# A change to a kernel

A Trainium2 kernel in raw Bass. Each change is traced through the code before it is run; then its result is given, and at the end why.

## The inputs

From the reference program:

~~~python
kernel_name = 'mk_xattn_ffn_d1_seqx_r4_db7af0'
~~~

The reference program's inputs, by name, type and shape:

~~~text
x: float32 [8, 256, 256]
ctx_1024: float32 [8, 77, 256]
itok_BxS_0_1023: int32 [8, 256]
itok_BxS2_0_2047: int32 [8, 77]
L0_xattn_q1_w: float32 [256, 256]
L0_xattn_q2_w: float32 [256, 256]
L0_xattn_kv1_w: float32 [512, 256]
L0_xattn_kv2_w: float32 [512, 256]
L0_xattn_proj_w: float32 [256, 256]
L0_xattn_proj_b: float32 [256]
L0_xattn_norm_w: float32 [256]
L0_xattn_lambda_1: float32 [1, 16, 1, 1]
L0_xattn_lambda_2: float32 [1, 16, 1, 1]
L0_ffn_gate_w: float32 [8, 256]
L0_ffn_gate_up_proj: float32 [8, 2048, 256]
L0_ffn_down_proj: float32 [8, 256, 1024]
~~~

## The kernel

This version passes the check below. Parts that the changes do not touch are left out, as marked.

~~~python
from contextlib import ExitStack
import numpy as np
import concourse.bass as bass
from concourse import mybir
F32 = mybir.dt.float32
BF16 = mybir.dt.bfloat16
F16 = mybir.dt.float16
I32 = mybir.dt.int32
U32 = mybir.dt.uint32
ALU = mybir.AluOpType
ACT = mybir.ActivationFunctionType
AX = mybir.AxisListType
P = 128
B, S, D = 8, 256, 256
SK = 77
H, HD = 16, 16
E, FF = 8, 1024
T = B * S
TT = T // P
TPB = S // P
KC = D // P
FC = FF // P
CAP = 512
SUB = CAP // P
NS = (2 * T + E * (CAP - 1)) // CAP
NTP = NS * SUB
CANDS = (288, 304, 320, 352, 384, 448, CAP)
NM = (T - 1) // CANDS[0]
SCALE = HD ** -0.5
VW = HD + 1
BG = B // 2
KW = BG * SK
W1N, W2N = KC * 2 * FF, FC * D
EW = 2 * (W1N + W2N)
CH = 1024
NCH = (W1N + W2N) // CH
EARLY = 4
STG = 2
ATT = [*range(EARLY * NCH), E * NCH - 2, E * NCH - 1]
LATE = [(n, half * CH // 2) for n in range(EARLY * NCH, E * NCH - 2) for half in range(2)]
LSTG = 4
UNITS = (2, 10, 1, 1, 2, 1)
NU = sum(UNITS)
FILL = [FC * s + c for s, chunks in enumerate(((3, 4, 5, 6), (3,), (1, 3, 5, 6, 7), (1, 3, 5, 6, 7), (1, 2, 3, 5, 6, 7), (1, 2, 3, 5, 6, 7))) for c in chunks]
FILL_HI = [k - 1 if k >= 2 * FC and k % FC == 1 else k for k in FILL]
JL = 4
LAST = NTP - SUB
RG = 4
def moe_attention_kernel(nc, x, ctxT, wqT, wkT, wvT, projT, proj_b, norm_w, lam1, lam2, gateT, w1, w2, out):
    ctx = ExitStack()
    with ctx:
        def sb(name, shape, dt):
            return ctx.enter_context(nc.sbuf_tensor(name, shape, dt))
        def sem(name):
            return ctx.enter_context(nc.semaphore(name))
        WE = sb("WE", [P, E, EW], BF16)
        FB = sb("FB", [P, 26624 // 2], BF16)
# ... lines 58 to 62 left out
        def carver(flat, limit):
            at = [0]
            def take(n, dt=F32, parts=P):
                size = n * (2 if dt in (BF16, F16) else 4) // 2
                size += size % 2
                v = flat[0:parts, at[0]:at[0] + size]
                at[0] += size
                assert at[0] <= limit, (at[0], limit)
                return v if dt == BF16 else v.bitcast(dt)
            return take
# ... lines 73 to 77 left out
        qst = [big(H * S, BF16).rearrange("p (h q) -> p h q", h=H) for _ in range(2)]
        kst = [big(H * 2 * SK, BF16).rearrange("p (h n) -> p h n", h=H) for _ in range(2)]
        VWP = H * VW + 16
# ... lines 81 to 113 left out
        kh = [setup(4 * KW, BF16).rearrange("p (m n) -> p m n", m=4) for _ in range(2)]
        kl = [setup(4 * KW, BF16).rearrange("p (m n) -> p m n", m=4) for _ in range(2)]
        after = carver(tail, 2 * W1N)
# ... lines 117 to 169 left out
        banks = ctx.enter_context(nc.psum_tensor("bank", [P, 8, 512], F32))
# ... lines 171 to 176 left out
        def turned_bank(n):
            return turn_bank if n < 2 * NS - 1 else bank[0]
        def y_bank(s, kc):
            return bank[4 + (KC * s + kc) % 3]
        QROWS = 3 * HD + 2
        qd = [nc.dram_tensor(f"q_parts{p}", [2, QROWS, H, S], BF16, kind="Internal").ap() for p in range(2)]
        kd = [nc.dram_tensor(f"k_parts{n}", [2, 3 * HD, H, KW], BF16, kind="Internal").ap() for n in range(2)]
        xs = nc.dram_tensor("x_parts", [T + SUB * P, 2 * D], BF16, kind="Internal").ap()
        wd = nc.dram_tensor("w_parts", [P, 2 * W2N], BF16, kind="Internal").ap()
# ... lines 186 to 196 left out
        kd_out = [sem(f"kd_out{n}") for n in range(2)]
# ... lines 198 to 203 left out
        stack0_ready = sem("stack0_ready")
        stack1_ready = sem("stack1_ready")
        xa_in = sem("xa_in")
        x1_in = sem("x1_in")
        ln1_stats = sem("ln1_stats")
        ln1_var = sem("ln1_var")
# ... lines 210 to 275 left out
        pool_step = sem("pool_step")
        kst_in = [[sem(f"kst_in{p}{half}") for half in range(2)] for p in range(2)]
# ... lines 278 to 293 left out
        PE_PLAN = (
# ... lines 295 to 299 left out
        ACT_PLAN = (
# ... lines 301 to 304 left out
        DVE_PLAN = (
            ("QL", 1, 2), ("MX", 0, 1), ("MX", 1, 1), ("DV", 0, -1), ("MX", 2, 1), ("MX", 3, 1), ("N2", 1, -2), ("LN", 0, 3), ("MX", 4, 1),
            ("MX", 5, 1), ("DV", 1, -1), ("MX", 6, 1), ("MX", 7, 1), ("P1", 0, -1), ("LC", 0, -2), ("MX", 8, 1), ("MX", 9, 1), ("MX", 10, 1),
            ("P2", 0, -1), ("MX", 11, 1), ("NEG", 0, 1), ("QL", 0, 3), ("XL", 0, -2), ("XL", 1, -2), ("P1", 1, -1), ("N2", 0, -1), ("P2", 1, -1),
            ("LC", 1, -2), ("LS", 0, 4))
        POOL_PLAN = (
            ("L", 9, -1), ("L", 10, -1), ("L", 11, -1), ("L", 0, 0), ("RM", 1, -2), ("L", 1, 0), ("L", 2, 0), ("R2", 0, -2), ("R2", 1, -2),
            ("L", 3, 0), ("RS", 0, 3), ("L", 4, 0), ("L", 5, 0), ("L", 6, 0), ("L", 7, 0), ("RS", 1, 3), ("RM", 0, -1), ("L", 8, 0))
        SP_PLAN = (
            ("QI", 1, 1), ("OX", 0, -3), ("OX", 1, -3), ("W", 2, 0), ("QOH", 0, 2), ("OO", 0, -2), ("XD", 0, -1), ("QOL", 0, 2), ("W", 0, 1),
            ("OO", 1, -2), ("QOH", 1, 2), ("QOL", 1, 2), ("XA", 0, 4), ("W", 1, 1), ("QI", 0, 2), ("SH", 0, 1))
        FIRST = {"XT": 3, "XC": 3, "Q": 3, "QH": 3, "QL": 2, "QOH": 2, "QOL": 2, "QI": 2, "LS": 3, "RS": 3, "LN": 3, "XA": 4, "SC": 1,
                 "MX": 1, "W": 0}
        SPLIT_FIRST = 2
        Z = TT - 4
        PE_END = (("X2", Z), ("DT", Z + 2), ("DT", Z + 3), ("X2", Z + 1), ("LG", Z), ("OT", Z + 2), ("PJ", Z + 2), ("OT", Z + 3), ("LG", Z + 1),
                  ("PJ", Z + 3), ("X2", Z + 2), ("X2", Z + 3), ("LG", Z + 2), ("LG", Z + 3))
        ACT_END = (("C2", Z), ("XH", Z), ("XH", Z + 1), ("SQ", Z + 2), ("OC", Z + 2), ("C2", Z + 1), ("SQ", Z + 3), ("OC", Z + 3), ("C2", Z + 2),
                   ("XH", Z + 2), ("C2", Z + 3), ("XH", Z + 3))
        DVE_END = (("N2", Z + 1), ("XL", Z), ("DV", Z + 2), ("DV", Z + 3), ("LC", Z), ("P1", Z + 2), ("P2", Z + 2), ("LC", Z + 1), ("P1", Z + 3),
                   ("P2", Z + 3), ("XL", Z + 1), ("N2", Z + 2), ("N2", Z + 3), ("XL", Z + 2), ("LC", Z + 2), ("XL", Z + 3), ("LC", Z + 3))
        END_BANK = {("X2", Z + 1): 0, ("LG", Z): 1, ("PJ", Z + 3): 0, ("LG", Z + 1): 4, ("OT", Z + 3): 6, ("X2", Z + 2): 5, ("LG", Z + 2): 2,
                    ("X2", Z + 3): 6, ("LG", Z + 3): 1}
        def bank_no(kind, n):
            return END_BANK.get((kind, n), {"OT": 5, "PJ": 7, "X2": 7, "LG": 5}[kind])
        def steps(plan, end=None):
            rest = []
            for b in range(B + 3):
                for kind, i, ahead in plan:
                    if FIRST.get(kind, 0) <= b + ahead < B:
                        if end is None or b < B:
                            yield kind, i, b + ahead
                        else:
                            rest.append((kind, TPB * (b + ahead) + i))
            assert end is None or sorted(rest) == sorted(end)
            for kind, n in end or ():
                yield kind, n % TPB, n // TPB
        def keys_written(engine):
            engine.wait_ge(kd_out[0], 16 * 4)
            engine.wait_ge(kd_again, 16 * 2)
            engine.wait_ge(kd_out[1], 16 * 6)
        def piece_of(b, w):
            n = SPLIT_FIRST + 3 * b + w
            return n if n < len(ATT) else None
        def score_group(g):
            u, t = g // 2, g % 2
            return t, range(3 * u, min(3 * u + 3, H))
        def piece(n):
            e, c = n // NCH, n % NCH
            if c < W1N // CH:
                return w1[e, :, c * CH:(c + 1) * CH], c * CH, W1N
            c -= W1N // CH
            return w2[e, :, c * CH:(c + 1) * CH], 2 * W1N + c * CH, W2N
        def parts(n):
            _, o, apart = piece(ATT[n])
            if n >= EARLY * NCH:
                return split[n % 2][:, 0, :], split[n % 2][:, 1, :]
            e = n // NCH
            return WE[:, e, o:o + CH], WE[:, e, o + apart:o + apart + CH]
        def late_parts(j):
            n, at = LATE[j]
            _, o, apart = piece(n)
            return [WE[:, n // NCH, x + at:x + at + CH // 2] for x in (o, o + apart)]
        def x2T_of(n):
            return oT if n == TT - 1 else x2T
        def gathered(c):
            return y_sb[c % 2].bitcast(BF16) if 2 <= c < 4 else xg[c % 2]
        def result_tile(c):
            return xg[c % 2].bitcast(F32) if LAST <= c < LAST + 2 else y_sb[c % 2]
        @block.sync
        def _(sp):
            def load_x(b):
                if b > 1:
                    sp.wait_ge(xn_ready, 2 * b if b > 2 else 2)
                sp.dma_start(xd if b == 1 else xa, x[b * S:(b + 1) * S, :].rearrange("(t p) n -> p t n", p=P)).then_inc(x1_in if b == 1 else xa_in, 16)
# ... lines 380 to 389 left out
            def load_piece(n):
                if n >= STG:
                    sp.wait_ge(w_lo, 4 * (n - STG + 1))
                sp.dma_start(stage[n % STG], piece(ATT[n])[0]).then_inc(stage_in[n % STG], 16)
            def park_piece(n):
                sp.wait_ge(w_lo, 4 * (n + 1))
                for i in range(2):
                    o = i * W2N + (n - EARLY * NCH) * CH
                    sp.dma_start(wd[:, o:o + CH], split[n % 2][:, i, :]).then_inc(split_out, 16)
            def load_late(j):
                n, at = LATE[j]
                if j < LSTG:
                    sp.wait_ge(pv_mm, H * B)
                elif j < LSTG + NU:
                    sp.wait_ge(diff_mm, j - LSTG + 1)
                else:
                    sp.wait_ge(late_lo, j - LSTG - NU + 1)
                if j == NU:
                    sp.wait_ge(xgt_mm, SUB)
                sp.dma_start(late_stage[j % LSTG], piece(n)[0][:, at:at + CH // 2]).then_inc(late_in[j % LSTG], 16)
            def stack_out(dst, r, parts, a, done):
                rows = dst[a, r * HD:(r + 1) * HD].rearrange("d (j half) n -> j d (half n)", half=2)
                src = parts[:, 2 * a:2 * a + 2, :].rearrange("p m n -> p (m n)")
                sp.dma_start(rows, src).then_inc(done, 16)
            def queries_out(b, a):
                if b >= 2:
                    for half in range(2):
                        sp.wait_ge(qst_in[b % 2][half], 32 * (b // 2))
                sp.wait_ge(qh_ready, 2 * b + a + 1)
                stack_out(qd[b % 2], 0, qh, a, qd_out)
                stack_out(qd[b % 2], 1, qh, a, qd_out)
            def queries_lo_out(b, a):
                sp.wait_ge(ql_ready, 2 * b + a + 1)
                stack_out(qd[b % 2], 2, ql, a, qd_out)
            def keys_in(b, half):
                heads = slice(half * H // 2, (half + 1) * H // 2)
                if b >= 2:
                    sp.wait_ge(st_mm, H * (b - 2) + (half + 1) * H // 2)
                for a in range(2):
                    n = b % BG * SK
                    sp.dma_start(kst[b % 2][64 * a:64 * a + 3 * HD, heads, a * SK:(a + 1) * SK],
                                 kd[b // BG][a, :, heads, n:n + SK]).then_inc(kst_in[b % 2][half], 16)
            def queries_in(b, half):
                heads = slice(half * H // 2, (half + 1) * H // 2)
                sp.wait_ge(qd_out, 96 * (b + 1))
                for a in range(2):
                    sp.dma_start(qst[b % 2][64 * a:64 * a + QROWS, heads, :], qd[b % 2][a, :, heads, :]).then_inc(qst_in[b % 2][half], 16)
            def shifts(b):
                sp.wait_ge(mT_ready, b + 1)
                for a in range(2):
                    sp.dma_start(qst[b % 2][64 * a + 48:64 * a + 50, :, :], mT[2 * H * a:2 * H * (a + 1), :]).then_inc(m_in, 16)
            sp.wait_ge(stack0_ready, 1)
            for p in range(2):
                for a in range(2):
                    sp.dma_start(qd[p][a, 3 * HD:QROWS, :, :].rearrange("r h q -> r (h q)"),
                                 qst[0][0:2].rearrange("p h q -> p (h q)")).then_inc(zq_out, 16)
            for n in range(STG):
                load_piece(n)
            def keys_out(n, a):
                sp.wait_ge(kh_ready, 4 * n + 2 * a + 2)
                stack_out(kd[n], 0, kh[n], a, kd_out[n])
                sp.wait_ge(kl_ready, 4 * n + 2 * a + 2)
                stack_out(kd[n], 1, kl[n], a, kd_out[n])
            for a in range(2):
                keys_out(0, a)
            for a in range(2):
                queries_out(0, a)
                queries_lo_out(0, a)
            sp.wait_ge(stack0_ready, 3)
            sp.wait_ge(zq_out, 64)
            for half in range(2):
                queries_in(0, half)
            for a in range(2):
                stack_out(kd[0], 2, kh[0], a, kd_again)
            for a in range(2):
                keys_out(1, a)
                stack_out(kd[1], 2, kh[1], a, kd_out[1])
            for a in range(2):
                queries_out(1, a)
                queries_lo_out(1, a)
            sp.wait_ge(kd_out[0], 16 * 4)
            sp.wait_ge(kd_again, 16 * 2)
            sp.wait_ge(stack1_ready, 3)
            for half in range(2):
                keys_in(1, half)
            for n in range(STG, SPLIT_FIRST + STG):
                load_piece(n)
            for half in range(2):
                queries_in(1, half)
            load_x(3)
            sp.wait_ge(zero_ready, 1)
            for i in range(SUB):
                sp.dma_start(xs[T + i * P:T + (i + 1) * P, :], o_sb[:, 0, :].bitcast(BF16)).then_inc(pads_out, 16)
                sp.dma_start(out[T + i * P:T + (i + 1) * P, :], o_sb[:, 0, :]).then_inc(pads_out, 16)
            sp.wait_ge(kd_out[1], 16 * 6)
            for kind, i, b in steps(SP_PLAN):
                r = b * S + i * P
                if kind == "QI":
                    keys_in(b, i)
                    queries_in(b, i)
# ... lines 490 to 513 left out
            def turn_tile(s, i):
                c = SUB * s + i
                sp.wait_ge(xg_in[c % 2], 16 * (c // 2))
                if s >= 2:
                    sp.wait_ge(g_mm, FC * (s - 1))
                sp.dma_start(xgT[s % 2][:, :, i * P:(i + 1) * P], xg[c % 2].rearrange("p (k f) -> p k f", k=4), transpose=True).then_inc(xg_turned[c % 2], 16)
            def park_in():
                sp.wait_ge(split_out, 64)
                sp.wait_ge(late_lo, len(LATE) - NU)
                sp.dma_start(WE[:, E - 1, 2 * W1N:EW], wd).then_inc(parked_in, 16)
# ... lines 524 to 536 left out
        def _(pool):
            pool_count = [0]
            def step(ins, n=pool_count):
                ins.then_inc(pool_step, 1)
                n[0] += 1
                pool.wait_ge(pool_step, n[0])
            step(nc.gpsimd.memset(identf[:, :], 0.0))
            nc.gpsimd.affine_select(out=identf[:, :], in_=identf[:, :], compare_op=ALU.not_equal, fill=1.0, base=0,
                                    pattern=[[-1, P]], channel_multiplier=1).then_inc(const_ready, 1)
            step(nc.gpsimd.memset(negh, -0.5))
            def lo_part(n, quarter):
                hi, lo = parts(n)
                c = slice(quarter * CH // 4, (quarter + 1) * CH // 4)
                pool.wait_ge(w_hi, n + 1)
                nc.gpsimd.tensor_tensor(lo[:, c], stage[n % STG][:, c], hi[:, c], ALU.subtract).then_inc(w_lo, 1)
            def routing_constants():
                pool.wait_ge(v_ready, B)
                keys_written(pool)
                step(nc.gpsimd.memset(r_ones, 1.0))
                nc.gpsimd.iota(r_rank, [[0, TT], [-1, E]], base=E, channel_multiplier=0, allow_small_or_imprecise_dtypes=True).then_inc(rconst_ready, 1)
                nc.gpsimd.iota(r_iota, [[1, P]], base=0, channel_multiplier=0, allow_small_or_imprecise_dtypes=True).then_inc(rconst_ready, 1)
                nc.gpsimd.iota(r_tok, [[P, TT]], base=1, channel_multiplier=1, allow_small_or_imprecise_dtypes=True).then_inc(rconst_ready, 1)
                nc.gpsimd.iota(r_pad.rearrange("p (s i) -> p s i", i=SUB), [[0, NS], [P, SUB]], base=T + 1, channel_multiplier=1, allow_small_or_imprecise_dtypes=True).then_inc(rconst_ready, 1)
                nc.gpsimd.affine_select(out=r_before, in_=r_ones, compare_op=ALU.is_gt, fill=0.0, base=0,
                                        pattern=[[1, P]], channel_multiplier=-1).then_inc(rconst_ready, 1)
                for j, size in enumerate(CANDS):
                    nc.gpsimd.iota(r_multiple[:, j, :], [[size, NM]], base=size, channel_multiplier=0, allow_small_or_imprecise_dtypes=True).then_inc(rconst_ready, 1)
                nc.gpsimd.memset(r_one8, 1.0).then_inc(rconst_ready, 1)
                step(nc.gpsimd.memset(r_reset.rearrange("p e t -> p (e t)"), 1.0))
                nc.gpsimd.memset(r_reset[:, :, 0:1], 0.0).then_inc(rconst_ready, 1)
            def add_epsilon(w, t, src, src_sem, k, mul, eps, done):
                pool.wait_ge(src_sem, k + 1)
                nc.gpsimd.tensor_scalar(veps[:, w, t:t + 1], src, mul, eps, ALU.mult, ALU.add).then_inc(done, 1)
            def inverse_root(w, t, src_sem, k, done):
                pool.wait_ge(src_sem, k + 1)
                nc.gpsimd.tensor_tensor(rstd[:, w, t:t + 1], veps[:, w, t:t + 1], negh[:, 0:1], ALU.pow).then_inc(done, 1)
            def ln1(b):
                for t in range(TPB):
                    add_epsilon(0, t, mv[:, 0, t, 1:2], ln1_stats, TPB * b + t, 1.0, 1e-5, ln1_var)
                    inverse_root(0, t, ln1_var, TPB * b + t, ln1_rstd)
            ln1(0)
            pool.wait_ge(xn_ready, TPB)
            for k in range(KC):
                pool.dma_start(pj_sb[:, k, :], projT[k * P:(k + 1) * P, :]).then_inc(smalls_in, 16)
                pool.dma_start(gate_sb[:, k, :], gateT[k * P:(k + 1) * P, :]).then_inc(smalls_in, 16)
                pool.dma_start(normw[:, k:k + 1], norm_w[k * P:(k + 1) * P, :]).then_inc(smalls_in, 16)
            pool.dma_start(bias_bc, proj_b.partition_broadcast(P)).then_inc(smalls_in, 16)
            pool.dma_start(lams[:, 0, :], lam1.partition_broadcast(P)).then_inc(smalls_in, 16)
            pool.dma_start(lams[:, 1, :], lam2.partition_broadcast(P)).then_inc(smalls_in, 16)
            ln1(1)
            nc.gpsimd.memset(qst[1].rearrange("p h q -> p (h q)").bitcast(F32), 0.0).then_inc(stack1_ready, 1)
            step(nc.gpsimd.memset(kst[1].rearrange("p h n -> p (h n)").bitcast(F32), 0.0))
            nc.gpsimd.memset(kst[1][32:64, :, 0:SK], 1.0).then_inc(stack1_ready, 1)
            nc.gpsimd.memset(kst[1][96:128, :, SK:2 * SK], 1.0).then_inc(stack1_ready, 1)
            pool.wait_ge(stack1_ready, 3)
            ln1(2)
            for n in range(SPLIT_FIRST):
                for quarter in range(4):
                    lo_part(n, quarter)
            routing_constants()
            for kind, i, b in steps(POOL_PLAN):
                if kind == "RS":
                    add_epsilon(0, i, mv[:, 0, i, 1:2], ln1_stats, TPB * b + i, 1.0, 1e-5, ln1_var)
                    inverse_root(0, i, ln1_var, TPB * b + i, ln1_rstd)
                if kind == "RM":
                    add_epsilon(2, i, sumsq[:, i:i + 1], ss_ready, TPB * b + i, 1.0 / D, 1e-6, rms_var)
                    inverse_root(2, i, rms_var, TPB * b + i, rms_ready)
                if kind == "R2":
                    add_epsilon(1, i, mv[:, 1, i, 1:2], ln2_stats, TPB * b + i, 1.0, 1e-5, ln2_var)
# ... lines 606 to 608 left out
            for i in range(TPB):
                pool.wait_ge(xm_out[i], 16 * B)
                pool.wait_ge(x2_out[i], 16 * B)
            pool.wait_ge(idx_ready, 1)
            def gather(c):
                if c in (4, 5):
                    pool.wait_ge(xgt_mm, c - 3)
                if c >= 6:
                    pool.wait_ge(xg_turned[c % 2], 16 * (c // 2 - 2))
                pool.indirect_dma_start(out=gathered(c), out_offset=None, in_=xs,
                                        in_offset=bass.IndirectOffsetOnAxis(ap=slot_tok[:, c:c + 1].bitcast(U32), axis=0),
                                        ).then_inc((xg_first if 2 <= c < 4 else xg_in)[c % 2], 16)
            def scatter(c):
                pool.wait_ge(y_ready, c + 1)
                if c >= SUB and c % SUB == 0:
                    for p in range(2):
                        pool.wait_ge(y_out[p], 8 * c)
                pool.indirect_dma_start(out=out, out_offset=bass.IndirectOffsetOnAxis(ap=slot_tok[:, c:c + 1].bitcast(U32), axis=0),
                                        in_=result_tile(c), in_offset=None, compute_op=ALU.add).then_inc(y_out[c % 2], 16)
# ... lines 628 to 644 left out
            for p in range(2):
                pool.wait_ge(y_out[p], 8 * NTP)
        @block.scalar
        def _(act):
            def hi_part(n):
                act.wait_ge(stage_in[n % STG], 16 * (n // STG + 1))
                if n == EARLY * NCH:
                    act.wait_ge(v_ready, B)
                    keys_written(act)
                nc.scalar.activation(parts(n)[0], stage[n % STG], ACT.Copy).then_inc(w_hi, 1)
            def xnT_copy(b):
                act.wait_ge(xt_mm, b + 1)
                if 2 * b > 0:
                    act.wait_ge(q_mm, 2 * b)
                nc.scalar.activation(xnT.rearrange("p k n -> p (k n)"), A6[:, :], ACT.Copy).then_inc(xnT_ready, 1)
            def q_hi(b, a):
                act.wait_ge(q_mm, 2 * b + a + 1)
                if 96 * b > 0:
                    act.wait_ge(qd_out, 96 * b)
                nc.scalar.activation(qh[:, 2 * a:2 * a + 2, :].rearrange("p m n -> p (m n)"), (A6, A7)[a][:, :], ACT.Copy).then_inc(qh_ready, 1)
            def mt_copy(b):
                act.wait_ge(mt_mm, b + 1)
                if 32 * b > 0:
                    act.wait_ge(m_in, 32 * b)
                nc.scalar.activation(mT[0:64, :], A6[0:64, 0:S // 2].bitcast(BF16), ACT.Copy).then_inc(mT_ready, 1)
            def exp(b, h):
                n = b * H + h
                act.wait_ge(st_mm, n + 1)
                if n >= 8:
                    act.wait_ge(pv_mm, 4 * (n // 4 - 1))
                nc.scalar.activation(pr[n % 8][0:SK, :], st_bank[h % 2][0:SK, :], ACT.Exp).then_inc(p_ready, 1)
            def ots_copy(b, g):
                act.wait_ge(pv_mm, H * b + 4 * g + 4)
                if TPB * b > 0:
                    act.wait_ge(dt_mm, TPB * b)
                nc.scalar.activation(ots[:, g, :], ot_bank[:, :], ACT.Copy).then_inc(ots_ready, 1)
            def square(n, i):
                act.wait_ge(o_ready, n + 1)
                if n > 0:
                    act.wait_ge(ss_ready, n)
                nc.scalar.activation(sq_junk, o_sb[:, i, :], ACT.Square, accum_out=sumsq[:, i:i + 1]).then_inc(ss_ready, 1)
            def oT_copy(n):
                act.wait_ge(otr_mm, n + 1)
                if n > 0:
                    act.wait_ge(pj_mm, n)
                nc.scalar.activation(oT, bank[bank_no("OT", n)][:, 0:KC * P], ACT.Copy).then_inc(oT_ready, 1)
            def x2_hi(b, i):
                act.wait_ge(x2_ready, TPB * b + i + 1)
                if b > 0:
                    act.wait_ge(x2_out[i], 16 * b)
                nc.scalar.activation(x2s[:, i, 0, :], x2[:, i, :], ACT.Copy).then_inc(x2h_ready, 1)
            def x2T_copy(n):
                act.wait_ge(x2t_mm, n + 1)
                if n == TT - 1:
                    act.wait_ge(pj_mm, TT)
                elif n > 0:
                    act.wait_ge(lg_mm, n)
                nc.scalar.activation(x2T_of(n), bank[bank_no("X2", n)][:, 0:KC * P], ACT.Copy).then_inc(x2T_ready, 1)
            def keys_hi(n, m):
                act.wait_ge(kv_mm, 4 * n + m + 1)
                nc.scalar.activation(kh[n][:, m, :], k_bank[n][m][:, 0:KW], ACT.Copy, scale=SCALE).then_inc(kh_ready, 1)
            def values(b):
                act.wait_ge(v_mm, b + 1)
                if b == 0:
                    act.wait_ge(vp_ready, 1)
                v = vp[0:SK, b, 0:H * VW].rearrange("p (h d) -> p h d", h=H)[:, :, 0:HD]
                nc.scalar.activation(v, v_bank[b % 2][0:SK, 0:D].rearrange("p (h d) -> p h d", h=H), ACT.Copy).then_inc(v_ready, 1)
            xnT_copy(0)
            for m in range(4):
                keys_hi(0, m)
            for a in range(2):
                q_hi(0, a)
            act.wait_ge(kd_out[0], 16 * 4)
            act.wait_ge(stack0_ready, 3)
            for a in range(2):
                rows = slice(64 * a, 64 * a + 2 * HD), slice(64 * a + 2 * HD, 64 * a + 3 * HD)
                for to, r in zip(rows, (2 * HD, HD)):
                    act.dma_start(kst[0][to, :, a * SK:(a + 1) * SK], kd[0][a, 0:r, :, 0:SK]).then_inc(kst_in[0][0], 16)
            for m in range(4):
                keys_hi(1, m)
            xnT_copy(1)
            values(0)
            values(1)
            hi_part(0)
            q_hi(1, 0)
            hi_part(1)
            q_hi(1, 1)
            values(2)
            xnT_copy(2)
            for b in range(3, 7):
                values(b)
            mt_copy(0)
            act.wait_ge(mT_ready, 1)
            for a in range(2):
                act.dma_start(qst[0][64 * a + 48:64 * a + 50, :, :], mT[2 * H * a:2 * H * (a + 1), :]).then_inc(m_in, 16)
            values(7)
            q_hi(2, 0)
            exp(0, 0)
            q_hi(2, 1)
            hi_part(2)
            hi_part(3)
            def late_hi_part(j):
                act.wait_ge(late_in[j % LSTG], 16 * (j // LSTG + 1))
                nc.scalar.activation(late_parts(j)[0], late_stage[j % LSTG], ACT.Copy).then_inc(late_hi, 1)
            def difference(j):
                act.wait_ge(diff_mm, j + 1)
                nc.scalar.activation(late_parts(j)[1], bank[(3, 4)[j % 2]][:, :], ACT.Copy).then_inc(diff_ready, 1)
            keys_written(act)
            for kind, i, b in steps(ACT_PLAN, ACT_END):
                n = TPB * b + i
                if kind == "E":
                    exp(b, i)
                if kind == "OS":
                    ots_copy(b, i)
                if kind == "XC":
                    xnT_copy(b)
                if kind == "QH":
                    q_hi(b, i)
                if kind == "MC":
                    mt_copy(b)
                if kind == "SQ":
                    square(n, i)
# ... lines 767 to 774 left out
            def xgT_copy(i):
                act.wait_ge(xgt_mm, i + 1)
                nc.scalar.activation(xgT[0][:, :, i * P:(i + 1) * P], first_bank[i][:, 0:2 * P].bitcast(BF16).rearrange("p (c n) -> p c n", c=4),
                                     ACT.Copy).then_inc(xgT_by_act, 1)
# ... lines 779 to 791 left out
            def silu(k):
                act.wait_ge(g_mm, k + 1)
                if k >= 2:
                    act.wait_ge(lo_ready, k - 1)
                nc.scalar.activation(hid[k % 2], up_bank[k % 2][0][:, :], ACT.Silu).then_inc(sil_ready, 1)
            def hidden_hi(k):
                act.wait_ge(h_ready, k + 1)
                if k >= 3:
                    act.wait_ge(d_mm, k - 2)
                nc.scalar.activation(hT[k % 3][:, 0, :], hid[k % 2], ACT.Copy).then_inc(hi_ready, 1)
            def yT_copy(s, kc):
                act.wait_ge(d_mm, FC * (s + 1))
                if s > 0:
                    act.wait_ge(yt_mm, 2 * s)
                nc.scalar.activation(yT[:, kc, :], y_bank(s, kc)[:, :], ACT.Copy).then_inc(yT_ready[kc], 1)
# ... lines 807 to 820 left out
        def _(dve):
            count = [0]
            def step(ins):
                count[0] += 1
                ins.then_inc(dve_step, 1)
                dve.wait_ge(dve_step, count[0])
            def x_of(b):
                return xd if b == 1 else xa
            def ln1_stats_of(b):
                dve.wait_ge(*((x1_in, 16) if b == 1 else (xa_in, 16 * max(b, 1))))
                for t in range(TPB):
                    if b > 0:
                        dve.wait_ge(xn_ready, TPB * b)
                    step(nc.vector.bn_stats(bn[:, 0, t, :], x_of(b)[:, t, :]))
                    nc.vector.bn_aggr(mv[:, 0, t, :], bn[:, 0, t, :]).then_inc(ln1_stats, 1)
            def ln1_norm(b):
                for t in range(TPB):
                    dve.wait_ge(ln1_rstd, TPB * b + t + 1)
                    if b > 0:
                        dve.wait_ge(xt_mm, b)
                    nc.vector.tensor_scalar(xn[:, t, :], x_of(b)[:, t, :], mv[:, 0, t, 0:1], rstd[:, 0, t:t + 1],
                                            ALU.subtract, ALU.mult).then_inc(xn_ready, 1)
# ... lines 843 to 845 left out
            ln1_norm(0)
            nc.vector.memset(qst[0].rearrange("p h q -> p (h q)").bitcast(F32), 0.0).then_inc(stack0_ready, 1)
            nc.vector.memset(o_sb[:, 0, :], 0.0).then_inc(zero_ready, 1)
            def keys_lo(n, m):
                dve.wait_ge(kh_ready, 4 * n + m + 1)
                nc.vector.scalar_tensor_tensor(out=kl[n][:, m, :], in0=k_bank[n][m][:, 0:KW], scalar=SCALE, in1=kh[n][:, m, :],
                                               op0=ALU.mult, op1=ALU.subtract).then_inc(kl_ready, 1)
            step(nc.vector.memset(kst[0].rearrange("p h n -> p (h n)").bitcast(F32), 0.0))
            keys_lo(0, 0)
            nc.vector.memset(kst[0][32:64, :, 0:SK], 1.0).then_inc(stack0_ready, 1)
            keys_lo(0, 1)
            nc.vector.memset(kst[0][96:128, :, SK:2 * SK], 1.0).then_inc(stack0_ready, 1)
            keys_lo(0, 2)
            nc.vector.memset(vp[:, :, 0:H * VW].rearrange("p b (h d) -> p b h d", h=H)[:, :, :, HD], 1.0).then_inc(vp_ready, 1)
            nc.vector.memset(vp[:, :, H * VW:VWP], 1.0).then_inc(vp_ready, 1)
            keys_lo(0, 3)
            ln1_stats_of(1)
            def q_lo(b, a):
                dve.wait_ge(qh_ready, 2 * b + a + 1)
                m = slice(2 * a, 2 * a + 2)
                nc.vector.tensor_tensor(ql[:, m, :].rearrange("p m n -> p (m n)"), (A6, A7)[a][:, :], qh[:, m, :].rearrange("p m n -> p (m n)"),
                                        ALU.subtract).then_inc(ql_ready, 1)
            def maxima(b, g):
                t, heads = score_group(g)
                k = len(heads)
                dve.wait_ge(sc_mm, 12 * b + g + 1)
                nc.vector.tensor_reduce(mx[:, t, :, heads[0]:heads[0] + k].rearrange("p a h -> p h a"),
                                        sc_bank[g % 2][:, 0:2 * SK * k].rearrange("p (h a k) -> p h a k", a=2, k=SK), AX.X, ALU.max).then_inc(mx_ready, 1)
            def negate(b):
                dve.wait_ge(mx_ready, 12 * (b + 1))
                if b > 0:
                    dve.wait_ge(mt_mm, b)
                src = mx.rearrange("p t a h -> p (t a) h")
                hi, lo = (mneg.rearrange("p t a s h -> p (t a) s h")[:, :, k, :] for k in range(2))
                step(nc.vector.tensor_scalar(hi, src, -1.0, None, ALU.mult))
                nc.vector.scalar_tensor_tensor(out=lo, in0=src, scalar=-1.0, in1=hi,
                                               op0=ALU.mult, op1=ALU.subtract).then_inc(mneg_ready, 1)
            q_lo(0, 0)
            q_lo(0, 1)
            ln1_norm(1)
            for m in range(4):
                keys_lo(1, m)
            ln1_stats_of(2)
            ln1_norm(2)
            for g in range(4):
                maxima(0, g)
            q_lo(1, 0)
            for g in range(4, 6):
                maxima(0, g)
            q_lo(1, 1)
            for g in range(6, 12):
                maxima(0, g)
            negate(0)
            dve.wait_ge(smalls_in, 16 * 9)
            for k in range(KC):
                nc.vector.tensor_scalar(pj_sb[:, k, :], pj_sb[:, k, :], normw[:, k:k + 1], None, ALU.mult).then_inc(pj_ready, 1)
            step(nc.vector.tensor_tensor(lams[:, 2, :], lams[:, 1, :], lams[:, 0, :], ALU.subtract))
            step(nc.vector.tensor_scalar(lams[:, 2, :], lams[:, 2, :], -0.1, None, ALU.add))
            ln1_stats_of(3)
            q_lo(2, 0)
            for kind, i, b in steps(DVE_PLAN, DVE_END):
                n = TPB * b + i
                if kind == "LS":
                    ln1_stats_of(b)
                if kind == "LN":
                    ln1_norm(b)
                if kind == "QL":
                    q_lo(b, i)
# ... lines 914 to 966 left out
            def bc(v, n):
                return v.unsqueeze(2).broadcast_to([P, v.shape[1], n])
# ... lines 969 to 995 left out
            J = len(CANDS)
# ... lines 997 to 1028 left out
            for q in range(RG):
                G = 2 * TT // JL // RG
                g = slice(q * G, (q + 1) * G)
                def spread(v, n):
                    return v[:, g, :].unsqueeze(2).broadcast_to([P, G, n, JL])
# ... lines 1034 to 1066 left out
            def hidden(k):
                dve.wait_ge(sil_ready, k + 1)
                nc.vector.tensor_tensor(hid[k % 2], hid[k % 2], up_bank[k % 2][1][:, :], ALU.mult).then_inc(h_ready, 1)
            def hidden_lo(k):
                dve.wait_ge(hi_ready, k + 1)
                nc.vector.tensor_tensor(hT[k % 3][:, 1, :], hid[k % 2], hT[k % 3][:, 0, :], ALU.subtract).then_inc(lo_ready, 1)
            def yT_copy(s):
                dve.wait_ge(d_mm, FC * (s + 1))
                if s > 0:
                    dve.wait_ge(yt_mm, 2 * s)
                nc.vector.tensor_copy(yT[:, 1, :], y_bank(s, 1)[:, :]).then_inc(yT_ready[1], 1)
            def result(c):
                dve.wait_ge(yt_mm, c // 2 + 1)
                if LAST <= c < LAST + 2:
                    dve.wait_ge(xg_turned[c % 2], 32 * (NS - 1))
                elif c >= LAST + 2:
                    dve.wait_ge(y_out[c % 2], 16 * (c // 2 - 1))
                elif c >= 2:
                    dve.wait_ge(y_out[c % 2], 16 * (c // 2))
                turned = turned_bank(c // 2)[:, c % 2 * D:(c % 2 + 1) * D]
                nc.vector.tensor_scalar(result_tile(c), turned, slot_w[:, c:c + 1], None, ALU.mult).then_inc(y_ready, 1)
            def late_lo_part(j):
                dve.wait_ge(late_hi, j + 1)
                hi, lo = late_parts(j)
                nc.vector.tensor_tensor(lo, late_stage[j % LSTG], hi, ALU.subtract).then_inc(late_lo, 1)
# ... lines 1092 to 1112 left out
        def _(pe):
            taken = {n: None for n in range(8)}
            def bank_for(n, sem_name, value):
                if taken[n]:
                    pe.wait_ge(*taken[n])
                taken[n] = (sem_name, value)
                return bank[n]
            pe.wait_ge(const_ready, 1)
            def transposed_x(b):
                pe.wait_ge(xn_ready, TPB * (b + 1))
                A = bank_for(6, xnT_ready, b + 1)
                for k in range(KC):
                    for t in range(TPB):
                        ins = nc.tensor.transpose(A[:, k * S + t * P:k * S + (t + 1) * P], xn[:, t, k * P:(k + 1) * P], identf[:, :])
                ins.then_inc(xt_mm, 1)
            def queries(b, a):
                pe.wait_ge(wq_in, 16 * KC)
                pe.wait_ge(xnT_ready, b + 1)
                A = bank_for(6 + a, ql_ready, 2 * b + a + 1)
                for half in range(2):
                    m = 2 * a + half
                    for k in range(KC):
                        ins = nc.tensor.matmul(A[:, half * S:(half + 1) * S], wq_sb[:, k, m * P:(m + 1) * P], xnT[:, k, :],
                                               start=(k == 0), stop=(k == KC - 1))
                ins.then_inc(q_mm, 1)
            def scores_for_max(b, g):
                t, heads = score_group(g)
                if g == 0:
                    pe.wait_ge(kl_ready, 4)
                if g % 4 == 0 and g < 8:
                    pe.wait_ge(qst_in[b % 2][g // 4], 32 * (b // 2 + 1))
                    keys = 32 * (b // 2 + 1) if b % 2 else 32 * (b // 2) + 64 * (g == 0)
                    if keys > 0:
                        pe.wait_ge(kst_in[b % 2][g // 4], keys)
                if 12 * b + g - 1 > 0:
                    pe.wait_ge(mx_ready, 12 * b + g - 1)
                for n, h in enumerate(heads):
                    ins = nc.tensor.matmul(sc_bank[g % 2][:, 2 * SK * n:2 * SK * (n + 1)], qst[b % 2][:, h, t * P:(t + 1) * P], kst[b % 2][:, h, :],
                                           start=True, stop=True)
                ins.then_inc(sc_mm, 1)
            def transposed_max(b):
                pe.wait_ge(mneg_ready, b + 1)
                A = bank_for(6, mT_ready, b + 1)
                for t in range(TPB):
                    ins = nc.tensor.transpose(A[0:64, t * 64:(t + 1) * 64].bitcast(BF16), mneg[:, t].rearrange("p a s h -> p (a s h)"), ident[:, :])
                ins.then_inc(mt_mm, 1)
            def scores(b, h):
                n = H * b + h
                if h == 0:
                    pe.wait_ge(m_in, 32 * (b + 1))
                    pe.wait_ge(kl_ready, 8)
                if n - 1 > 0:
                    pe.wait_ge(p_ready, n - 1)
                for a in range(2):
                    ins = nc.tensor.matmul(st_bank[h % 2][0:SK, a * S:(a + 1) * S], kst[b % 2][:, h, a * SK:(a + 1) * SK], qst[b % 2][:, h, :],
                                           start=True, stop=True)
                ins.then_inc(st_mm, 1)
            def weighted_values(b, g):
                n = 4 * b + g
                if n == 0:
                    pe.wait_ge(v_ready, B)
                    pe.wait_ge(vp_ready, 2)
                if n > 0:
                    pe.wait_ge(ots_ready, n)
                pe.wait_ge(p_ready, 4 * n + 4)
                for i in range(4):
                    h = 4 * g + i
                    nc.tensor.matmul(ot_bank[32 * i:32 * i + 32, :], vp[0:SK, b, h * VW:h * VW + 32], pr[(4 * n + i) % 8][0:SK, :],
                                     start=True, stop=True).then_inc(pv_mm, 1)
            def heads_to_tokens(n, i):
                pe.wait_ge(ots_ready, 4 * (n // TPB) + 4)
                for a in range(2):
                    A = bank_for((2 if n == TT - 1 else 5) + a, o_ready, n + 1)
                    for g in range(4):
                        c = a * S + i * P
                        ins = nc.tensor.transpose(A[:, g * P:(g + 1) * P], ots[:, g, c:c + P], identf[:, :])
                ins.then_inc(dt_mm, 1)
            def turned(src, src_sem, n, done, bank_no, taken_by):
                pe.wait_ge(src_sem, n + 1)
                A = bank_for(bank_no, taken_by, n + 1)
                for k in range(KC):
                    ins = nc.tensor.transpose(A[:, k * P:(k + 1) * P], src[:, k * P:(k + 1) * P], identf[:, :])
                ins.then_inc(done, 1)
            def product(src, src_sem, n, weights, width, done, bank_no, taken_by):
                pe.wait_ge(src_sem, n + 1)
                A = bank_for(bank_no, taken_by, n + 1)
                for k in range(KC):
                    ins = nc.tensor.matmul(A[:, 0:width], src[:, k * P:(k + 1) * P], weights[:, k, :], start=(k == 0), stop=(k == KC - 1))
                ins.then_inc(done, 1)
# ... lines 1202 to 1205 left out
            def keys(n):
                for m in range(4):
                    if n == 1 and m >= 2:
                        pe.wait_ge(kl_ready, m + 1)
                    for k in range(KC):
                        ins = nc.tensor.matmul(k_bank[n][m][:, 0:KW], wk_sb[:, k, m * P:(m + 1) * P], ctx_sb[:, k, n * KW:(n + 1) * KW],
                                               start=(k == 0), stop=(k == KC - 1))
                    ins.then_inc(kv_mm, 1)
            def values(b):
                if b == 0:
                    pe.wait_ge(wv_in, 16 * KC)
                if b < 2:
                    pe.wait_ge(kl_ready, 5 + b)
                else:
                    pe.wait_ge(v_ready, b - 1)
                for k in range(KC):
                    ins = nc.tensor.matmul(v_bank[b % 2][0:SK, 0:D], ctx_sb[:, k, b * SK:(b + 1) * SK], wv_sb[:, k, :],
                                           start=(k == 0), stop=(k == KC - 1))
                ins.then_inc(v_mm, 1)
            keys(0)
            queries(0, 0)
            queries(0, 1)
            keys(1)
            transposed_x(1)
            values(0)
            values(1)
            scores_for_max(0, 0)
            scores_for_max(0, 1)
            queries(1, 0)
            scores_for_max(0, 2)
            scores_for_max(0, 3)
            queries(1, 1)
            scores_for_max(0, 4)
            scores_for_max(0, 5)
            values(2)
            scores_for_max(0, 6)
            scores_for_max(0, 7)
            transposed_x(2)
            values(3)
            scores_for_max(0, 8)
            scores_for_max(0, 9)
            values(4)
            scores_for_max(0, 10)
            scores_for_max(0, 11)
            values(5)
            values(6)
            transposed_max(0)
            values(7)
            queries(2, 0)
            scores(0, 0)
            scores(0, 1)
            queries(2, 1)
            scores_for_max(1, 0)
            scores_for_max(1, 1)
            pe.wait_ge(pj_ready, 2)
            pe.wait_ge(smalls_in, 16 * 9)
            unit = [0]
            def differences(n):
                for j in range(unit[0], unit[0] + n):
                    if j == 0:
                        pe.wait_ge(neg_ready, 1)
# ... lines 1267 to 1273 left out
                    nc.tensor.matmul(to, identf[:, :], late_stage[j % LSTG], start=True, stop=False)
                    nc.tensor.matmul(to, nident, late_parts(j)[0], start=False, stop=True).then_inc(diff_mm, 1)
                unit[0] += n
            for kind, i, b in steps(PE_PLAN, PE_END):
# ... lines 1278 to 1326 left out
            def turned_rows(i):
                pe.wait_ge((xg_in if i < 2 else xg_first)[i % 2], 16)
                A = first_bank[i][:, 0:2 * P].bitcast(BF16)
                for c in range(4):
                    ins = nc.tensor.transpose(A[:, c * P:(c + 1) * P], gathered(i)[:, c * P:(c + 1) * P], ident[:, :])
                ins.then_inc(xgt_mm, 1)
            clamped = "the vector engine bounds the table by min and max before it stores it"
            def slot_table():
                _, v = nc.values_load_multi_w_load_instructions(slot_at[0:1, :], engines=[pe.engine], min_val=0, max_val=(E - 1) * EW,
                                                                skip_runtime_bounds_check_because=clamped)
                return v[0:NS], [nc.s_assert_within(n, 1, CAP, skip_runtime_bounds_check_because=clamped) for n in v[NS:2 * NS]]
            def set_length(s):
                pe.move_shape([long[s % 2]], [[(1, length[s])]])
# ... lines 1340 to 1379 left out
            def turned_result(s, half):
                for kc in range(KC):
                    pe.wait_ge(yT_ready[kc], s + 1)
                if 0 < 2 * s + half < 2 * NS - 1:
                    pe.wait_ge(y_ready, 2 * (2 * s + half))
                for i in range(2):
                    r = (2 * half + i) * P
                    for kc in range(KC):
                        ins = nc.tensor.transpose(turned_bank(2 * s + half)[:, i * D + kc * P:i * D + (kc + 1) * P], yT[:, kc, r:r + P], identf[:, :])
                ins.then_inc(yt_mm, 1)
# ... lines 1390 to 1417 left out
_SHAPES = {"x": (T, D), "ctxT": (D, B * SK), "wqT": (D, 2 * D), "wkT": (D, 2 * D), "wvT": (D, D), "projT": (D, D),
           "proj_b": (D,), "norm_w": (D, 1), "lam1": (H,), "lam2": (H,), "gateT": (D, E), "w1": (E, P, W1N), "w2": (E, P, W2N)}
def kernel(**inputs):
# ... lines 1421 to 1425 left out
    def by_half(w1, w2):
        return np.stack([w1, w2]).reshape(2, H // 2, 2, HD, D).transpose(4, 0, 2, 1, 3).reshape(D, 2 * D)
# ... lines 1428 to 1443 left out
    args = [nc.dram_tensor(n, shape, F32, kind="ExternalInput").ap() for n, shape in _SHAPES.items()]
    out = nc.dram_tensor("out", (T + SUB * P, D), F32, kind="ExternalOutput").ap()
# ... lines 1446 to 1449 left out
~~~

## The check

Each version is built for the chip and then run in the instruction-level simulator with its race detector on. The run must end, and the outputs must be finite and agree with the reference within bounds. A version can fail by a data race, a semaphore race, a deadlock, NaN or inf, wrong values, a read of memory that it has not written, or a refusal by the build. The simulator fills memory that was never written with NaN and refuses most reads of bytes that still belong to an earlier tile.

## Change 1, to the kernel above

~~~diff
--- before.py
+++ after.py
@@ -313,7 +313,7 @@
         SP_PLAN = (
             ("QI", 1, 1), ("OX", 0, -3), ("OX", 1, -3), ("W", 2, 0), ("QOH", 0, 2), ("OO", 0, -2), ("XD", 0, -1), ("QOL", 0, 2), ("W", 0, 1),
             ("OO", 1, -2), ("QOH", 1, 2), ("QOL", 1, 2), ("XA", 0, 4), ("W", 1, 1), ("QI", 0, 2), ("SH", 0, 1))
-        FIRST = {"XT": 3, "XC": 3, "Q": 3, "QH": 3, "QL": 2, "QOH": 2, "QOL": 2, "QI": 2, "LS": 3, "RS": 3, "LN": 3, "XA": 4, "SC": 1,
+        FIRST = {"XT": 3, "XC": 3, "Q": 3, "QH": 3, "QL": 2, "QOH": 2, "QOL": 2, "QI": 2, "LS": 4, "RS": 4, "LN": 4, "XA": 4, "SC": 1,
                  "MX": 1, "W": 0}
         SPLIT_FIRST = 2
         Z = TT - 4
@@ -456,27 +456,31 @@
                 queries_out(0, a)
                 queries_lo_out(0, a)
             sp.wait_ge(stack0_ready, 3)
+            sp.wait_ge(kd_out[0], 16 * 4)
+            for a in range(2):
+                rows = slice(64 * a, 64 * a + 2 * HD), slice(64 * a + 2 * HD, 64 * a + 3 * HD)
+                for to, r in zip(rows, (2 * HD, HD)):
+                    sp.dma_start(kst[0][to, :, a * SK:(a + 1) * SK], kd[0][a, 0:r, :, 0:SK]).then_inc(kst_in[0][0], 16)
             sp.wait_ge(zq_out, 64)
             for half in range(2):
                 queries_in(0, half)
             for a in range(2):
                 stack_out(kd[0], 2, kh[0], a, kd_again)
             for a in range(2):
-                keys_out(1, a)
-                stack_out(kd[1], 2, kh[1], a, kd_out[1])
-            for a in range(2):
                 queries_out(1, a)
                 queries_lo_out(1, a)
-            sp.wait_ge(kd_out[0], 16 * 4)
+            load_x(3)
             sp.wait_ge(kd_again, 16 * 2)
             sp.wait_ge(stack1_ready, 3)
             for half in range(2):
                 keys_in(1, half)
+            for half in range(2):
+                queries_in(1, half)
+            for a in range(2):
+                keys_out(1, a)
+                stack_out(kd[1], 2, kh[1], a, kd_out[1])
             for n in range(STG, SPLIT_FIRST + STG):
                 load_piece(n)
-            for half in range(2):
-                queries_in(1, half)
-            load_x(3)
             sp.wait_ge(zero_ready, 1)
             for i in range(SUB):
                 sp.dma_start(xs[T + i * P:T + (i + 1) * P, :], o_sb[:, 0, :].bitcast(BF16)).then_inc(pads_out, 16)
@@ -574,6 +578,7 @@
                 for t in range(TPB):
                     add_epsilon(0, t, mv[:, 0, t, 1:2], ln1_stats, TPB * b + t, 1.0, 1e-5, ln1_var)
                     inverse_root(0, t, ln1_var, TPB * b + t, ln1_rstd)
+            nc.gpsimd.memset(qst[1].rearrange("p h q -> p (h q)").bitcast(F32), 0.0).then_inc(stack1_ready, 1)
             ln1(0)
             pool.wait_ge(xn_ready, TPB)
             for k in range(KC):
@@ -583,16 +588,16 @@
             pool.dma_start(bias_bc, proj_b.partition_broadcast(P)).then_inc(smalls_in, 16)
             pool.dma_start(lams[:, 0, :], lam1.partition_broadcast(P)).then_inc(smalls_in, 16)
             pool.dma_start(lams[:, 1, :], lam2.partition_broadcast(P)).then_inc(smalls_in, 16)
-            ln1(1)
-            nc.gpsimd.memset(qst[1].rearrange("p h q -> p (h q)").bitcast(F32), 0.0).then_inc(stack1_ready, 1)
             step(nc.gpsimd.memset(kst[1].rearrange("p h n -> p (h n)").bitcast(F32), 0.0))
             nc.gpsimd.memset(kst[1][32:64, :, 0:SK], 1.0).then_inc(stack1_ready, 1)
             nc.gpsimd.memset(kst[1][96:128, :, SK:2 * SK], 1.0).then_inc(stack1_ready, 1)
             pool.wait_ge(stack1_ready, 3)
+            ln1(1)
             ln1(2)
             for n in range(SPLIT_FIRST):
                 for quarter in range(4):
                     lo_part(n, quarter)
+            ln1(3)
             routing_constants()
             for kind, i, b in steps(POOL_PLAN):
                 if kind == "RS":
@@ -714,35 +719,29 @@
                 keys_hi(0, m)
             for a in range(2):
                 q_hi(0, a)
-            act.wait_ge(kd_out[0], 16 * 4)
-            act.wait_ge(stack0_ready, 3)
-            for a in range(2):
-                rows = slice(64 * a, 64 * a + 2 * HD), slice(64 * a + 2 * HD, 64 * a + 3 * HD)
-                for to, r in zip(rows, (2 * HD, HD)):
-                    act.dma_start(kst[0][to, :, a * SK:(a + 1) * SK], kd[0][a, 0:r, :, 0:SK]).then_inc(kst_in[0][0], 16)
             for m in range(4):
                 keys_hi(1, m)
             xnT_copy(1)
             values(0)
             values(1)
-            hi_part(0)
             q_hi(1, 0)
-            hi_part(1)
             q_hi(1, 1)
             values(2)
+            values(3)
+            hi_part(0)
+            hi_part(1)
             xnT_copy(2)
-            for b in range(3, 7):
-                values(b)
+            values(4)
+            values(5)
             mt_copy(0)
             act.wait_ge(mT_ready, 1)
             for a in range(2):
                 act.dma_start(qst[0][64 * a + 48:64 * a + 50, :, :], mT[2 * H * a:2 * H * (a + 1), :]).then_inc(m_in, 16)
+            values(6)
             values(7)
             q_hi(2, 0)
+            q_hi(2, 1)
             exp(0, 0)
-            q_hi(2, 1)
-            hi_part(2)
-            hi_part(3)
             def late_hi_part(j):
                 act.wait_ge(late_in[j % LSTG], 16 * (j // LSTG + 1))
                 nc.scalar.activation(late_parts(j)[0], late_stage[j % LSTG], ACT.Copy).then_inc(late_hi, 1)
@@ -754,6 +753,8 @@
                 n = TPB * b + i
                 if kind == "E":
                     exp(b, i)
+                    if b == 0 and i in (2, 4):
+                        hi_part(SPLIT_FIRST + i // 2 - 1)
                 if kind == "OS":
                     ots_copy(b, i)
                 if kind == "XC":
@@ -887,21 +888,19 @@
                 keys_lo(1, m)
             ln1_stats_of(2)
             ln1_norm(2)
-            for g in range(4):
+            q_lo(1, 0)
+            q_lo(1, 1)
+            for g in range(12):
                 maxima(0, g)
-            q_lo(1, 0)
-            for g in range(4, 6):
-                maxima(0, g)
-            q_lo(1, 1)
-            for g in range(6, 12):
-                maxima(0, g)
+                if g == 8:
+                    ln1_stats_of(3)
             negate(0)
             dve.wait_ge(smalls_in, 16 * 9)
             for k in range(KC):
                 nc.vector.tensor_scalar(pj_sb[:, k, :], pj_sb[:, k, :], normw[:, k:k + 1], None, ALU.mult).then_inc(pj_ready, 1)
             step(nc.vector.tensor_tensor(lams[:, 2, :], lams[:, 1, :], lams[:, 0, :], ALU.subtract))
             step(nc.vector.tensor_scalar(lams[:, 2, :], lams[:, 2, :], -0.1, None, ALU.add))
-            ln1_stats_of(3)
+            ln1_norm(3)
             q_lo(2, 0)
             for kind, i, b in steps(DVE_PLAN, DVE_END):
                 n = TPB * b + i
@@ -1229,32 +1228,26 @@
             transposed_x(1)
             values(0)
             values(1)
-            scores_for_max(0, 0)
-            scores_for_max(0, 1)
             queries(1, 0)
-            scores_for_max(0, 2)
-            scores_for_max(0, 3)
             queries(1, 1)
-            scores_for_max(0, 4)
-            scores_for_max(0, 5)
             values(2)
-            scores_for_max(0, 6)
-            scores_for_max(0, 7)
+            values(3)
+            for g in range(6):
+                scores_for_max(0, g)
             transposed_x(2)
-            values(3)
-            scores_for_max(0, 8)
-            scores_for_max(0, 9)
+            for g in range(6, 10):
+                scores_for_max(0, g)
             values(4)
             scores_for_max(0, 10)
             scores_for_max(0, 11)
             values(5)
+            transposed_max(0)
             values(6)
-            transposed_max(0)
             values(7)
             queries(2, 0)
+            queries(2, 1)
             scores(0, 0)
             scores(0, 1)
-            queries(2, 1)
             scores_for_max(1, 0)
             scores_for_max(1, 1)
             pe.wait_ge(pj_ready, 2)
~~~

### Trace

1. Hunks in order.
 - `FIRST`: LS, RS and LN start at batch 4 instead of 3.
 - SP prologue: the four `kst[0]` loads arrive from the scalar queue. `load_x(3)` moves ahead of the `kd_again` wait. `keys_out(1, a)`, its third copy and `load_piece(2..3)` move behind `queries_in(1, ...)`.
 - Pool: the `qst[1]` memset moves before `ln1(0)`, the `kst[1]` memsets before `ln1(1)`, and `ln1(3)` is added before `routing_constants()`.
 - ACT: the `kst[0]` DMAs and their two waits go. `hi_part(0)`, `hi_part(1)`, `values` and `q_hi(2, 1)` are reordered, and `hi_part(2)`, `hi_part(3)` move into the loop after `exp(0, 2)` and `exp(0, 4)`.
 - DVE: `q_lo(1, *)` precedes the maxima, `ln1_stats_of(3)` follows `maxima(0, 8)`, and `ln1_norm(3)` precedes the loop.
 - PE: `queries(1, *)`, `values`, `transposed_max(0)` and `queries(2, 1)` are reordered.

2. Is batch 3's norm done exactly once on each engine? LS has offset 4, so at b=0 it yields 4; 3 was never in the plan, and the explicit call survives. RS and LN have offset 3, so at b=0 they yielded 3; `FIRST` 4 drops that, and `ln1(3)` and `ln1_norm(3)` replace it. At b=1 they yield 4. `ln1_stats` reaches 8 before batch 4's waits for 9 and 10. The counts agree.

3. Do the moved `kst[0]` loads keep their orders? They need the zeros and ones of `kst[0]` and the data in `kd[0]`. SP executes `sp.wait_ge(stack0_ready, 3)` and `sp.wait_ge(kd_out[0], 16 * 4)`. The three increments of `stack0_ready` come from DVE, with the zero memset `step`ped before both ones memsets. `keys_out(0, a)` makes 4 DMAs, giving 64. Rows 64a..64a+47 are written by two disjoint DMAs per a. Four increments of 16 give `kst_in[0][0]` = 64, which `scores_for_max(0, 0)` asks for through `64 * (g == 0)`. At b=2, `keys_in(2, 0)` adds 32 and the wait is 96. This closes at the PE wait.

4. Does ACT lose an order with the removed `kd_out[0]` wait? `keys_hi(1, m)` writes `kh[1]`, a separate tile from `kh[0]`. `hi_part(0)` writes expert 0 of `WE`. `q_hi(1, 0)` still waits `qd_out` 96. `exp(0, 0)` follows `st_mm` 1, which follows `m_in` 32, hence all twelve maxima, hence `kst_in` 64, hence `kd_out[0]`. The order that matters survives by that chain; placement inside the carved region is in left-out lines.

5. Can SP stall at the early `load_x(3)`? It waits `xn_ready` 6. `ln1_norm(2)` needs `ln1_rstd` 6 from Pool's `ln1(2)`, and `xt_mm` 2 from `transposed_x(1)`. Pool reaches `ln1(2)` after memsets and `ln1(1)`, none needing SP beyond earlier loads. PE reaches `transposed_x(1)` after `keys(1)`, needing `kl_ready` 4. SP's preceding steps need `ql_ready` 4, which DVE now supplies before any maxima: `q_lo(1, *)` needs `qh_ready` 4, ACT needs `q_mm` 4, PE issues `queries(1, *)` straight after `values(1)`. The x tile is read for the last time by `ln1_norm(2)`, so the sixth `xn_ready` frees it. No cycle.

6. Does DVE hang inside the maxima? After g=8 it waits `xa_in` 48, fed by step 5, and `xn_ready` 6. PE meanwhile may issue groups up to 9 (`mx_ready` 8 for g=9) and needs nothing of those statistics. Then g=9..11 give `mx_ready` 12 and `negate(0)`. `ln1_norm(3)` waits `ln1_rstd` 7 and 8 and `xt_mm` 3. Pool's `ln1(3)` comes after `lo_part(0)` and `lo_part(1)`, needing `w_hi` 2 from ACT, which runs both parts after `values(3)` with their stages loaded at SP's start. `transposed_x(2)` is on PE before g=6. All are reachable.

7. Are the statistics buffers reused safely? `ln1_stats_of(3)` rewrites `bn` and `mv[:, 0]` after `dve.wait_ge(xn_ready, TPB * b)` = 6, when batch 2's `bn_aggr` has read `bn` and its normalisation has read `mv[:, 0]`. Pool rewrites `rstd` after `ln1_stats` 7, so after that too. `xn` is rewritten only after `xt_mm` 3.

8. PE banks. Bank 6 passes `transposed_x(1)` (freed by `xnT_ready` 2), `queries(1, 0)` (`ql_ready` 3), `transposed_x(2)` (`xnT_ready` 3), `transposed_max(0)` (`mT_ready` 1), `queries(2, 0)` (`ql_ready` 5). `bank_for` waits on each. Bank 7 passes `ql_ready` 2, then 4, then 6. Each awaited value comes from an engine that can arrive: ACT runs `xnT_copy(2)` before `values(4)`, and `mt_copy(0)` before `values(6)`. PE's `values(6)` waits `v_ready` 5 and `values(7)` waits 6, while ACT has run `values(4)` and `values(5)` before `mt_copy(0)`. `queries(2, 1)` before `scores(0, 0)` needs `xnT_ready` 3 and `ql_ready` 4, both past.

9. Are the early Pool memsets ordered? `qst[1]` gives `stack1_ready` 1, the two ones memsets 2 and 3, all on Pool, with `step` after the zeroing of `kst[1]`. SP waits 3 before `keys_in(1, ...)` and `queries_in(1, ...)`. Whether those bytes hold anything earlier is decided in left-out carving; the printed lines show no other user.

10. Does delaying `keys_out(1, a)` starve someone? Its third copy reads `kh[1]` after `kh_ready` 8 for a=1. Six DMAs give `kd_out[1]` 96, which Pool's `routing_constants()` and `keys_written(act)` await. After `load_x(3)`, which step 5 covers, SP gets there needing `kd_again` 32, `stack1_ready` 3 and `qd_out` 192, all from its own DMAs or from memsets. No wait on Pool's or ACT's later work precedes it. `load_piece(2)` and `load_piece(3)` need `w_lo` 4 and 8, given before Pool's `ln1(3)`.

11. Do the moved `hi_part(2)` and `hi_part(3)` close a cycle? At i=2 the index is 2, at i=4 it is 3. They wait `stage_in` 32 on slots 0 and 1, loaded by step 10. SP's plan then meets `("W", 2, 0)`, piece_of(0, 2) = 4, whose load waits `w_lo` 12, so `lo_part(2)`, so `w_hi` 3: after `exp(0, 2)`. `("W", 0, 1)` is piece 5, `w_lo` 16: after `exp(0, 4)`. Printed DVE steps before `LS` at b=0 (QL, MX, NEG) have no wait on SP's plan, so the exponentials progress. `XA` 4 waits `xn_ready` 8, already supplied. The in-order position of `hi_part(4)` in `ACT_PLAN` is left out; it would have to follow `exp(0, 4)`, since `w_hi` counts by order. Its stage cannot load before `hi_part(2)`.

12. Weighing: no printed wait fails, no buffer or bank loses its guard, and all counts agree. The riskiest new access is the piece split inside the exponentials, held by `w_hi`, `w_lo` and `stage_in`; its left-out neighbour leaves a residual deadlock risk. The moved `kst[0]` loads close at `sp.wait_ge(kd_out[0], 16 * 4)`. The forecast is a pass.

Verdict before the run: it passes the check (chance of passing: 83 in 100).

### Result

The version passed the check.

## Why change 1 passed

A near version failed with a data race:

~~~text
RaceCondition: Serialization hazard (Pool instruction with Q7 core 0 writing SBUF partitions 32-47 then Pool instruction with Q7 core 2 writing SBUF partitions 32-47): the earlier instruction is Pool instruction #24 and engine Pool is only synchronized with Pool instructions through #23 when the current instruction issues; two Q7 cores both reading, or both writing, the same 16 SBUF partitions at the same time can corrupt data and hang the Pool engine (seen on trn2 hardware). Make the Pool engine wait for the earlier instruction's completion before it issues the current one.
Earlier instruction:
[cut]
~~~

From that version to this one:

~~~diff
--- before.py
+++ after.py
@@ -592,4 +592,5 @@
             nc.gpsimd.memset(kst[1][32:64, :, 0:SK], 1.0).then_inc(stack1_ready, 1)
             nc.gpsimd.memset(kst[1][96:128, :, SK:2 * SK], 1.0).then_inc(stack1_ready, 1)
+            pool.wait_ge(stack1_ready, 3)
             ln1(1)
             ln1(2)
~~~

The place most easily broken is the Pool prologue, where the `kst[1]` memsets move ahead of `ln1(1)`. The memset on `kst[1][32:64, :, 0:SK]` starts at partition 32, so Q7 core 0 writes partitions 32-47. The next full-height instruction on Pool writes partitions 32-47 with core 2. In `ln1(1)` that is likely `add_epsilon`'s `tensor_scalar` into `veps`. The `kst[1][96:128, ...]` memset starts at partition 96 and has the same shape of risk.

The line that keeps it right is `pool.wait_ge(stack1_ready, 3)`, placed after the two memsets and before `ln1(1)`. The three increments come from the `qst[1]` memset and the two ones memsets, so 3 means both offset memsets have completed.

The near version differs only by lacking that line. Its message reports Pool synchronised only through #23 when a later instruction, core 2 on 32-47, issues after #24, core 0 on 32-47. That #24 is the partition-32 memset fits the cores; the message's instruction listing is cut. `ln1(1)`'s own wait on `ln1_stats` orders Pool with DVE, not with its own memset. The rule, that two cores must not write the same 16 partitions at once, comes from the message.

On a chip. No chip run of this version is shown, and a pass in the simulator leaves that open.

The trace in hindsight. The forecast was right. The schedule checks in steps 5, 6, 10 and 11 hold, and the pass bears out their finding of no cycle. Step 9 is where the real risk lay, and it did not reach it: it counted `stack1_ready` 1, 2 and 3 for SP's wait only, and never asked whether Pool's own next instruction was ordered behind the offset memsets. Step 12 named the split pieces as riskiest, which missed this place. Two details are off, though neither changes a conclusion. Step 6 lets PE issue groups up to 9, but after `maxima(0, 8)` `mx_ready` is 9, which lets group 10 issue too. Step 11 says that the DVE steps before `LS` have no wait on SP's plan, which holds only for their direct waits: `q_lo(3, 0)` waits `qh_ready` 7, and `q_hi(3, 0)` waits `qd_out` 288, which needs batch 2's copies from that plan. Step 9's doubt about the carved bytes and step 11's about `hi_part(4)` rested on left-out lines; for this check the result settles both.

To carry over. When Pool memsets that start at partition 32 or 96 are moved, check that Pool itself waits for their completion before its next instruction that writes those partitions through other Q7 cores.
